# A change to a kernel

A Trainium2 kernel in raw Bass. Each change is traced through the code before it is run; then its result is given, and at the end why.

## The inputs

From the reference program:

~~~python
kernel_name = 'mk_seq_postln_d1_jaxref_r4_5cb9ad'
_drawn_inputs = setup_inputs
def setup_inputs(seed: int=0):
    np.random.seed(seed)
    _w = jnp.asarray
    def _L0_attn_setup():
        import jax, jax.numpy as jnp
        import numpy as np
        B, S, E, H = (2, 512, 256, 16)
        D = E // H
        key = jax.random.key(seed)
        ks = jax.random.split(key, 8)
        hidden_states = jax.random.normal(ks[0], (B, S, E), dtype=jnp.float32)
        Wq = jax.random.normal(ks[1], (E, E), dtype=jnp.float32) * 0.02
        Wk = jax.random.normal(ks[2], (E, E), dtype=jnp.float32) * 0.02
        Wv = jax.random.normal(ks[3], (E, E), dtype=jnp.float32) * 0.02
        bq = jnp.zeros((E,), jnp.float32)
        bk = jnp.zeros((E,), jnp.float32)
        bv = jnp.zeros((E,), jnp.float32)
        eye = jnp.eye(E, dtype=jnp.float32)
        Wfq = eye + jax.random.normal(ks[4], (E, E), dtype=jnp.float32) * 0.02
        Wfk = eye + jax.random.normal(ks[5], (E, E), dtype=jnp.float32) * 0.02
        bfq = jnp.zeros((E,), jnp.float32)
        bfk = jnp.zeros((E,), jnp.float32)
        return dict(hidden_states=hidden_states, Wq=Wq, bq=bq, Wk=Wk, bk=bk, Wv=Wv, bv=bv, Wfq=Wfq, bfq=bfq, Wfk=Wfk, bfk=bfk)
    _L0_attn_in = _L0_attn_setup()
    def _L0_ffn_setup():
        import jax, jax.numpy as jnp
        import numpy as np
        B, S, D, T = (4, 1024, 256, 8)
        key = jax.random.key(seed)
        k1, k2, k3, k4 = jax.random.split(key, 4)
        x = jax.random.normal(k1, (B, S, D), dtype=jnp.float32)
        tile_sigs = jax.random.normal(k2, (T, D), dtype=jnp.float32)
        bound = 1.0 / np.sqrt(D)
        W = jax.random.uniform(k3, (T, D, D), minval=-bound, maxval=bound, dtype=jnp.float32)
        b = jax.random.uniform(k4, (T, D), minval=-bound, maxval=bound, dtype=jnp.float32)
        return {'x': x, 'tile_sigs': tile_sigs, 'W': W, 'b': b}
    _L0_ffn_in = _L0_ffn_setup()
    _d = {'L0_attn_hidden_states': _L0_attn_in['hidden_states'], 'L0_attn_Wq': _L0_attn_in['Wq'], 'L0_attn_bq': _L0_attn_in['bq'], 'L0_attn_Wk': _L0_attn_in['Wk'], 'L0_attn_bk': _L0_attn_in['bk'], 'L0_attn_Wv': _L0_attn_in['Wv'], 'L0_attn_bv': _L0_attn_in['bv'], 'L0_attn_Wfq': _L0_attn_in['Wfq'], 'L0_attn_bfq': _L0_attn_in['bfq'], 'L0_attn_Wfk': _L0_attn_in['Wfk'], 'L0_attn_bfk': _L0_attn_in['bfk'], 'L0_ffn_tile_sigs': _L0_ffn_in['tile_sigs'], 'L0_ffn_W': _L0_ffn_in['W'], 'L0_ffn_b': _L0_ffn_in['b']}
    _x0 = _d['L0_attn_hidden_states']
    _d['L0_attn_hidden_states'] = jax.random.normal(jax.random.fold_in(jax.random.key(seed), 1), (4, 1024, 256), dtype=_x0.dtype)
    del _x0
    return _d
def setup_inputs(seed=0):
    import zlib
    import numpy as np
    out = dict(_drawn_inputs(seed))
    spreads = {'L0_attn_bq': (0.0, 0.8),
     'L0_attn_bk': (0.0, 0.723),
     'L0_attn_bv': (0.0, 0.1),
     'L0_attn_bfq': (0.0, 0.414),
     'L0_attn_bfk': (0.0, 0.8)}
    factors = {'L0_attn_Wq': 3.13, 'L0_attn_Wfq': 3.15}
    for name, (base, spread) in spreads.items():
        noise = np.random.default_rng([zlib.crc32(name.encode()), seed]).standard_normal(out[name].shape)
        drawn = base * np.exp(spread * noise) if base else spread * noise
        out[name] = jnp.asarray(drawn.astype(out[name].dtype))
    for name, factor in factors.items():
        out[name] = (out[name] * factor).astype(out[name].dtype)
    return out
~~~

## The kernel

This version passes the check below. Parts that the changes do not touch are left out, as marked.

~~~python
from contextlib import ExitStack
import concourse.bass as bass
from concourse import mybir
F32 = mybir.dt.float32
F32R = mybir.dt.float32r
F16 = mybir.dt.float16
I32 = mybir.dt.int32
ALU = mybir.AluOpType
ACT = mybir.ActivationFunctionType
AX = mybir.AxisListType.X
P = 128
HEADS = 16
EPS = 1e-5
BATCH = 8
CHUNK = 4
NT = 32
def front_slot(t):
# ... lines 18 to 25 stand in the diff
    b = t // BATCH
    return max(front_slot(t) + 3, kv_slot(b - 1) + 2 if b else 0)
# ... lines 28 to 65 stand in the diff
    BATCHES = 4
# ... lines 67 to 73 stand in the diff
    ROW = E + 8
    REGION = N + P
    FILL = X * REGION
    WORDS = WORD_FIRST[-1]
    MOST = 24
    WHOLE = float(1 << 23)
    PAIRS = NT // 2
    XT_RING, X_RING, E_RING, ET_RING, Y_RING, XS_RING = 4, 16, 4, 11, 8, 8
    rows = nc.dram_tensor("routed_rows", (FILL + P, ROW), F32, kind="Internal").ap()
    with ExitStack() as ctx:
# ... lines 84 to 105 left out
        before = sb("before", [P, P], F16)
        ones = sb("ones", [P, P], F16)
# ... lines 108 to 119 left out
        filler = sb("filler", [P, ROW])
# ... lines 121 to 142 left out
        x1T = sb("x1T", [P, 2, 2, 2, P])
        best = sb("best", [P, GROUP_MOST])
        is_best = sb("is_best", [P, GROUP_MOST, X])
        first = sb("first", [P, GROUP_MOST])
        onehot = sb("onehot", [P, 2, 1 + GROUP_MOST, X], F16)
        at_row = sb("at_row", [P, GROUP_MOST, X])
# ... lines 149 to 162 left out
        expert_tab = sb("expert_tab", [P, WORDS], I32)
        pad_tab = sb("pad_tab", [P, X], I32)
        xs = sb("xs", [P, XS_RING, ROW])
        xs_id = sb("xs_id", [P, EXPERT_TILES], I32)
        xsT = sb("xsT", [P, 4, 2, P])
        yc = sb("yc", [P, Y_RING, E])
        c_stats = sb("c_stats", [P, EXPERT_TILES, 6])
        c_mv = sb("c_mv", [P, EXPERT_TILES, 2])
        c_lnv = sb("c_lnv", [P, EXPERT_TILES])
        c_rstd = sb("c_rstd", [P, EXPERT_TILES])
        c_nmr = sb("c_nmr", [P, EXPERT_TILES])
        o_sb = sb("o_sb", [P, Y_RING, E])
        assert X ** WORD <= 1 << 24
        low = [ctx.enter_context(nc.psum_tensor(f"bank{i}", [P, 512], F32)) for i in range(3)]
        pair_banks = ctx.enter_context(nc.psum_tensor("pair_banks", [P, 2, 512], F32))
        high = [ctx.enter_context(nc.psum_tensor(f"bank{i}", [P, 512], F32)) for i in range(5, 8)]
        bank = low + [pair_banks[:, i, :] for i in range(2)] + high
        fold_ps, fold_row_ps = bank[2][:, :], bank[6][:, 0:E]
        proj_ps = [bank[i][:, :].rearrange("p (k e) -> p k e", k=2) for i in range(2)]
# ... lines 182 to 197 stand in the diff
        def f_ps(n):
            return bank[f_bank(n)][:, 0:E]
        def xsT_ps(n):
            return bank[xsT_bank(n)][:, 0:E].rearrange("p (c t) -> p c t", c=2)
# ... lines 202 to 212 left out
        eT_ready, eT_saved, ctx_ready = sem("eT_ready"), sem("eT_saved"), sem("ctx_ready")
# ... lines 214 to 216 left out
        x1T_ready, x1T_saved, scored = sem("x1T_ready"), sem("x1T_saved"), sem("scored")
        best_ready, is_best_ready, ranked_best = sem("best_ready"), sem("is_best_ready"), sem("ranked_best")
        first_ready, onehot_ready, rank_ready = sem("first_ready"), sem("onehot_ready"), sem("rank_ready")
        at_row_ready, row_ready, carry_ready = sem("at_row_ready"), sem("row_ready"), sem("carry_ready")
        rows_stored = sems("rows_stored", len(CUTS))
        count_ready, count_read, table_step = sem("count_ready"), sem("count_read"), sem("table_step")
        row_tab_ready, expert_tab_ready = sem("row_tab_ready"), sem("expert_tab_ready")
        pads_ready, pads_stored = sem("pads_ready"), sem("pads_stored")
        xs_loaded, xs_id_saved = sems("xs_loaded", XS_RING), sem("xs_id_saved")
        xsT_ready, xsT_saved = sem("xsT_ready"), sem("xsT_saved")
        f_ready, f_biased, f_stats, f_mv = sem("f_ready"), sem("f_biased"), sem("f_stats"), sem("f_mv")
        f_lnv, f_rstd, f_nmr, f_normed = sem("f_lnv"), sem("f_rstd"), sem("f_nmr"), sem("f_normed")
# ... lines 229 to 238 left out
        def esums(t):
            return t // BATCH * (BATCH - 1) + max(t % BATCH, 1)
        def phase_of(cut_list, t):
            return min(k for k, cut in enumerate(cut_list) if t < cut)
        def expert_phase(n):
            return max(k for k, first_n in enumerate(PHASE_FIRST) if first_n <= n)
        def starts_word(n):
            return (n - PHASE_FIRST[expert_phase(n)]) % WORD == 0
        def load_experts(engine, n):
            k = expert_phase(n)
            engine.wait_ge(expert_tab_ready, k + 1)
            w = WORD_FIRST[k] + (n - PHASE_FIRST[k]) // WORD
            return engine.value_load(expert_tab[0:1, w:w + 1], min_val=0, max_val=X ** WORD - 1)
        def expert_columns(word, n):
            bits, i = X.bit_length() - 1, (n - PHASE_FIRST[expert_phase(n)]) % WORD
            return bass.ds(((word >> (bits * i)) & (X - 1)) * E, E)
        def projected(t):
# ... lines 256 to 269 stand in the diff
        def _(sp):
            def load_xT(c):
                if c >= 2:
                    sp.wait_ge(xTs_ready, CHUNK * (c - 1))
                sp.dma_start(xT_sb[:, c % 2, :, :], halves(xT[:, c * CHUNK * P:(c + 1) * CHUNK * P])
                             ).then_inc(xT_loaded[c % 2], 16)
            def load_x(c):
                ring = X_RING // CHUNK
                if c >= ring:
                    sp.wait_ge(y_ready, CHUNK // 2 * (c - ring + 1))
                sp.dma_start(x_sb[:, c % ring * CHUNK:c % ring * CHUNK + CHUNK, :],
                             x[c * CHUNK * P:(c + 1) * CHUNK * P, :].rearrange("(t p) e -> p t e", p=P)
                             ).then_inc(x_loaded[c % ring], 16)
            sp.dma_start(w_raw[:, 0], halves(Wk)).then_inc(wk_loaded, 16)
            sp.dma_start(w_raw[:, 1], halves(WfkT)).then_inc(wk_loaded, 16)
            load_xT(0)
            sp.dma_start(w_raw[:, 2], halves(Wq)).then_inc(wq_loaded, 16)
            sp.dma_start(w_raw[:, 3], halves(WfqT)).then_inc(wq_loaded, 16)
# ... lines 288 to 290 left out
            sp.dma_start(sigs[:, :, :], halves(sigsT)).then_inc(sigs_loaded, 16)
            sp.dma_start(wvT_sb[:, :, :], halves(WvT)).then_inc(wv_loaded, 16)
            sp.dma_start(bv_row[:, :], in_all(bv)).then_inc(wv_loaded, 16)
            for c in range(2, NT // CHUNK):
                load_xT(c)
                load_x(c)
                if c == 3:
                    for h in range(2):
                        sp.dma_start(w_sb[:, h, :].rearrange("p (x e) -> p x e", x=X),
                                     W[:, h * P:(h + 1) * P, :].rearrange("x p e -> p x e")).then_inc(wx_loaded, 16)
                if c == 4:
                    sp.dma_start(bias_sb[:, :], in_all(b.rearrange("x e -> (x e)"))).then_inc(wx_loaded, 16)
            def loaded_rows(table, i, count):
                return nc.values_load_multi_w_load_instructions(
                    table[0:1, i:i + count], engines=[mybir.EngineType.SP], min_val=0, max_val=FILL)[1]
            for k, (first_n, count) in enumerate(zip(PHASE_FIRST, ROW_TILES)):
# ... lines 307 to 327 stand in the diff
        @block.gpsimd
        def _(pool):
            pool.memset(ones[:, :], 1.0).then_inc(ones_ready, 1)
            pool.memset(ident[:, :], 0.0).then_inc(consts, 1)
            pool.memset(head_mask[:, :], 1.0).then_inc(consts, 1)
            pool.memset(before[:, :], 1.0).then_inc(consts, 1)
# ... lines 334 to 339 left out
            pool.memset(taken[:, X:X + 1], float(2 * FILL // P)).then_inc(consts, 1)
# ... lines 341 to 346 left out
            pool.memset(filler[:, :], 0.0).then_inc(consts, 1)
# ... lines 348 to 360 left out
            pool.iota(x1[:, :, E].bitcast(I32), pattern=[[P, NT]], base=0, channel_multiplier=1).then_inc(consts_v, 1)
            pool.dma_start(rows[FILL:FILL + P, :], filler[:, :]).then_inc(fill_stored, 16)
            last_row, last_token = pool.to_reg(FILL + P - 1), pool.to_reg(N - 1)
            pool.wait_ge(consts_v, 7)
            def expert_weights(c):
                pool.wait_ge(wx_loaded, 48)
                v = w_sb[:, c, :].rearrange("p (x e) -> p x e", x=X)[:, :, c * P:(c + 1) * P]
                pool.tensor_tensor(v, v, ident[:, None, :].to_broadcast([P, X, P]), ALU.add).then_inc(w_ready, 1)
            def sum_keys(t):
                b, k = divmod(t, BATCH)
# ... lines 371 to 381 left out
            def scatter_x1(t):
                g = max(g for g in range(len(GROUP_SIZES)) if GROUP_FIRST[g] <= t)
                pool.wait_ge(row_ready, g + 1)
                pool.wait_ge(x1_ready, t + 1)
                pool.indirect_dma_start(
                    out=rows, out_offset=bass.IndirectOffsetOnAxis(ap=row_of[:, t:t + 1], axis=0),
# ... lines 388 to 394 stand in the diff
                    in_=o_sb[:, n % Y_RING, :], in_offset=None, bounds_check=last_token,
                    oob_is_err=False).then_inc(out_stored[n % Y_RING], 16)
            for S in range(SLOTS):
                for t in fronts.get(S - 3, ()):
                    sum_keys(t)
                if S in (36, 38):
# ... lines 401 to 407 stand in the diff
            act.dma_start(b_col[:, 0], bk).then_inc(wk_loaded, 16)
            act.dma_start(bf_row[:, 0], in_all(bfk)).then_inc(wk_loaded, 16)
            act.dma_start(b_col[:, 1], bq).then_inc(wq_loaded, 16)
            act.dma_start(bf_row[:, 1], in_all(bfq)).then_inc(wq_loaded, 16)
            act.preload_act_table_set("natural_log_exp_and_others")
            def save_eT(t):
# ... lines 414 to 416 left out
                act.copy(eT_sb[:, t % ET_RING], eT_ps).then_inc(eT_saved, 1)
# ... lines 418 to 424 left out
            def deviations(p):
# ... lines 426 to 429 left out
            def save_x1T(p):
# ... lines 431 to 433 left out
                act.copy(x1T[:, p % 2], x1T_ps).then_inc(x1T_saved, 1)
            def save_gT(b):
                act.wait_ge(g_done, BATCH * (b + 1))
                if b:
                    act.wait_ge(kv_ready, b)
                act.copy(gT_sb[:, :, :], gT_ps).then_inc(gT_saved, 1)
            def normalise(t):
# ... lines 441 to 453 left out
            def save_xsT(n):
                act.wait_ge(xsT_ready, n + 1)
                if n >= 4:
                    act.wait_ge(f_ready, n - 3)
# ... lines 458 to 499 stand in the diff
                    normalise_expert(n)
        @block.vector
        def _(dve):
            def widen(i, loaded):
                dve.wait_ge(loaded, 64)
                dve.tensor_copy(b_wide[:, i], b_col[:, i, :, None].to_broadcast([P, 2, P])).then_inc(b_widened, 1)
# ... lines 506 to 522 left out
            def tables_start():
                dve.tensor_copy(falling[:, :, :], iota_i[:, None, 0:X].to_broadcast([P, GROUP_MOST, X])).then_inc(prep, 1)
# ... lines 525 to 527 left out
                dve.tensor_scalar(steps[:, :, X + 1], iota_j[:, :], -1.0, None, ALU.mult).then_inc(prep, 1)
# ... lines 529 to 550 left out
            def key_values(b):
                dve.wait_ge(kv_ready, b + 1)
                if b >= 2:
                    dve.wait_ge(ctx_ready, BATCH * (b - 1))
# ... lines 555 to 558 left out
                for h in range(2):
                    dve.scalar_tensor_tensor(out=kv_tmp[:, h, :], in0=bv_row[:, h * P:(h + 1) * P],
                                             scalar=ksum[:, h:h + 1], in1=kv_ps[:, h, :],
                                             op0=ALU.mult, op1=ALU.add).then_inc(kv_biased, 1)
                for h in range(2):
                    dve.tensor_scalar(kvd[:, b % 2, h, P:KVW], head_mask[:, :], ksum[:, h:h + 1], None,
                                      ALU.mult).then_inc(kvd_ready, 1)
                dve.wait_ge(kv_biased, 2 * b + 2)
                dve.tensor_tensor(kvd[:, b % 2, :, 0:P].rearrange("p c (h w) -> p c h w", w=HW),
                                  kv_tmp[:, :, :].rearrange("p c (h w) -> p c h w", w=HW),
                                  head_mask[:, None, :, None].to_broadcast([P, 2, HH, HW]),
                                  ALU.mult).then_inc(kvd_ready, 1)
# ... lines 571 to 573 left out
            def divide(p):
                dve.wait_ge(rden_ready, p + 1)
                dve.tensor_tensor(ctxn[:, p % 2].rearrange("p t (h w) -> p (t h) w", w=HW),
                                  ctx_pair[:, :, :, 0:P],
                                  rden[:, p % 2].rearrange("p t c h -> p (t c h)")[:, :, None]
                                  .to_broadcast([P, 2 * HEADS, HW]), ALU.mult).then_inc(ctxn_ready, 1)
# ... lines 580 to 585 left out
            def statistics(t):
# ... lines 587 to 592 left out
            def shifts(p):
                dve.wait_ge(rstd_ready, p + 1)
                dve.scalar_tensor_tensor(out=nmr[:, pair_of(p)], in0=mv[:, pair_of(p), 0], scalar=-1.0,
                                         in1=rstd[:, pair_of(p)], op0=ALU.mult, op1=ALU.mult).then_inc(nmr_ready, 1)
# ... lines 597 to 606 stand in the diff
                dve.wait_ge(is_best_ready, g + 1)
                dve.tensor_tensor(is_best[:, 0:size, :], is_best[:, 0:size, :], falling[:, 0:size, :],
                                  ALU.mult).then_inc(ranked_best, 1)
                yield
                dve.wait_ge(ranked_best, g + 1)
                dve.tensor_reduce(first[:, 0:size], is_best[:, 0:size, :], AX, ALU.max).then_inc(first_ready, 1)
# ... lines 613 to 615 left out
                    dve.wait_ge(rank_ready, g - 1)
                dve.tensor_tensor(hot, falling[:, 0:size, :], first[:, 0:size, None].to_broadcast([P, size, X]),
                                  ALU.is_equal).then_inc(onehot_ready, 1)
# ... lines 619 to 625 stand in the diff
                                      AX, ALU.add).then_inc(carry_ready, 1)
                yield
                dve.wait_ge(at_row_ready, g + 1)
                with nc.allow_low_precision(reason="row numbers are whole"):
                    dve.tensor_reduce(row_of[:, GROUP_FIRST[g]:GROUP_FIRST[g] + size], at_row[:, 0:size, :],
                                      AX, ALU.add).then_inc(row_ready, 1)
            table_steps = [0]
            def step(instruction):
# ... lines 634 to 637 left out
            def tables(k):
                J, first_n, last = ROW_TILES[k], PHASE_FIRST[k], k == len(CUTS) - 1
# ... lines 640 to 642 left out
                if last:
                    dve.tensor_scalar(pad_tab[:, :], count_ps, (P - 1) / 2, None, ALU.subtract).then_inc(pads_ready, 1)
                dve.tensor_scalar(tiles[:, 1:1 + X], count_ps, 1.0 / P, WHOLE, ALU.mult, ALU.add).then_inc(count_read, 1)
# ... lines 646 to 667 left out
                dve.tensor_scalar(row_tab[:, first_n:first_n + whole], off_f[:, 0:whole], -float(P), float(FILL),
                                  ALU.mult, ALU.min).then_inc(row_tab_ready, 1)
# ... lines 670 to 679 left out
                step(dve.tensor_reduce(packed_f[:, 0:words], packed[:, 0:whole].rearrange("p (k i) -> p k i", i=WORD),
                                       AX, ALU.add))
# ... lines 682 to 685 left out
                if not last:
                    step(dve.scalar_tensor_tensor(out=untaken[:, :], in0=tile_end[:, 0:X], scalar=float(J),
# ... lines 688 to 690 left out
                    step(dve.scalar_tensor_tensor(out=taken[:, 0:X], in0=tile_end[:, 1:1 + X], scalar=float(J),
# ... lines 692 to 694 left out
            def add_bias(n, word):
                dve.wait_ge(f_ready, n + 1)
                if n >= Y_RING:
                    dve.wait_ge(f_normed, n - Y_RING + 1)
                dve.tensor_tensor(yc[:, n % Y_RING, :], f_ps(n), bias_sb[:, expert_columns(word, n)],
# ... lines 700 to 706 stand in the diff
                dve.wait_ge(f_biased, n + 1)
                dve.bn_stats(c_stats[:, n, :], yc[:, n % Y_RING, :]).then_inc(f_stats, 1)
            def expert_moments(n):
                for i in group_of(n):
                    dve.wait_ge(f_stats, i + 1)
                    last = dve.bn_aggr(c_mv[:, i, :], c_stats[:, i, :])
                last.then_inc(f_mv, 1)
# ... lines 714 to 719 left out
            widen(1, wq_loaded)
            split(1)
            save_fold(1, bq_row)
# ... lines 723 to 754 stand in the diff
                next(routing, None)
                for t in fronts.get(S, ()):
                    if t:
# ... lines 758 to 781 stand in the diff
        def _(pe):
            def fold(i, loaded):
                pe.wait_ge(loaded, 64)
                for c in range(2):
                    for m in range(2):
                        last = pe.matmul(fold_ps[:, c * E:(c + 1) * E], w_raw[:, 2 * i, m, c * P:(c + 1) * P],
                                         w_raw[:, 2 * i + 1, m, :], start=(m == 0), stop=(m == 1))
                last.then_inc(fold_ready, 1)
                pe.wait_ge(b_widened, i + 1)
                for m in range(2):
# ... lines 792 to 801 stand in the diff
                    pe.wait_ge(neg_ready, 2 * (t - 2) + 2)
                for xi, wi in ((0, 0), (0, 1), (1, 0)):
                    for c in range(2):
                        last = pe.matmul(proj_ps[t % 2][:, part, :], xTs[:, t % XT_RING, xi, c, :],
                                         wkq[:, wi, c, part, :], start=(xi + wi + c == 0), stop=((xi, c) == (1, 1)))
                last.then_inc(proj_ready, 1)
            def key_products(t):
                b, k = divmod(t, BATCH)
# ... lines 810 to 816 left out
                for c in range(2):
                    last = pe.matmul(gT_ps[:, c, :], x_sb[:, t % X_RING, c * P:(c + 1) * P], ekn[:, t % E_RING, :],
                                     start=(k == 0 and c == 0), stop=(k == BATCH - 1), skip_group_check=True)
                last.then_inc(g_done, 1)
            def key_values(b):
# ... lines 822 to 828 left out
                pe.wait_ge(esum_ready, (b + 1) * (BATCH - 1))
                for h in range(2):
                    last = pe.matmul(ksum_ps[:, h:h + 1], esum[:, b % 2, h * P:(h + 1) * P], one_col[:, :],
                                     start=True, stop=True)
                last.then_inc(kv_ready, 1)
            def query_transposes(t):
                pe.wait_ge(exp_ready, 2 * t + 2)
                if t:
                    pe.wait_ge(eT_saved, t)
                for c in range(2):
                    last = pe.transpose(eT_ps[:, c, :], eq[:, t % E_RING, c * P:(c + 1) * P], ident[:, :])
                last.then_inc(eT_ready, 1)
            def contexts(t):
                pe.wait_ge(eT_saved, t + 1)
                if t >= 2:
                    pe.wait_ge(ctxn_ready, t // 2)
                if t % BATCH == 0:
                    pe.wait_ge(kvd_ready, 3 * (t // BATCH + 1))
                for h in range(2):
                    last = pe.matmul(ctx_pair[:, t % 2, h, :], eT_sb[:, t % ET_RING, h, :],
                                     kvd[:, t // BATCH % 2, h, :], start=True, stop=True)
                last.then_inc(ctx_ready, 1)
            def token_transposes(p):
                pe.wait_ge(x1_ready, 2 * p + 2)
                if p:
                    pe.wait_ge(x1T_saved, p)
                for t in range(2):
                    for c in range(2):
                        last = pe.transpose(x1T_ps[:, t, c, :], x1[:, 2 * p + t, c * P:(c + 1) * P], ident[:, :])
                last.then_inc(x1T_ready, 1)
            def scores(p):
                g = max(g for g in range(len(GROUP_SIZES)) if GROUP_FIRST[g] <= 2 * p)
# ... lines 861 to 874 stand in the diff
                size = GROUP_SIZES[g]
                hot = onehot[:, g % 2]
                pe.wait_ge(onehot_ready, g + 1)
                if g == 0:
# ... lines 879 to 889 stand in the diff
                pe.wait_ge(carry_ready, g + 1)
                pe.wait_ge(at_row_ready, g + 1)
                pe.matmul(count_ps, ones[:, :], onehot[:, 1 - g % 2, 0, :], start=True, stop=False)
                pe.matmul(count_ps, ones[:, :], rounding[:, 1 if k == len(CUTS) - 1 else 0, :],
                          start=False, stop=True).then_inc(count_ready, 1)
            def expert_transposes(n):
                pe.wait_ge(xs_loaded[n % XS_RING], 16 * (n // XS_RING + 1))
# ... lines 897 to 901 left out
                elif xsT_bank(n) == 2:
                    pe.wait_ge(eT_saved, NT)
                else:
                    pe.wait_ge(ctxn_ready, PAIRS)
                for c in range(2):
                    last = pe.transpose(xsT_ps(n)[:, c, :], xs[:, n % XS_RING, c * P:(c + 1) * P], ident[:, :])
                last.then_inc(xsT_ready, 1)
            def expert_products(n, word):
# ... lines 910 to 913 left out
                elif f_bank(n) < 2:
                    pe.wait_ge(neg_ready, 2 * NT)
                else:
                    pe.wait_ge(ctxn_ready, PAIRS)
                for c in range(2):
                    last = pe.matmul(f_ps(n), xsT[:, n % 4, c, :], w_sb[:, c, expert_columns(word, n)],
# ... lines 920 to 926 stand in the diff
            pe.wait_ge(fold_saved, 2)
            fold(1, wq_loaded)
            pe.wait_ge(fold_saved, 4)
# ... lines 930 to 933 left out
            for S in range(SLOTS):
                for t in fronts.get(S, ()):
                    if t:
                        project(t, slice(0, 2))
                for t in gs.get(S, ()):
                    key_products(t)
# ... lines 940 to 961 stand in the diff
def kernel(**inputs):
    import numpy as np
    import concourse.bacc as bacc
    from concourse.bass_utils import run_bass_kernel_spmd
    a = {k.split("_", 2)[2]: np.asarray(v) for k, v in inputs.items()}
    B, S, E = a["hidden_states"].shape
# ... lines 968 to 984 left out
~~~

## The check

Each version is built for the chip and then run in the instruction-level simulator with its race detector on. The run must end, and the outputs must be finite and agree with the reference within bounds. A version can fail by a data race, a semaphore race, a deadlock, NaN or inf, wrong values, a read of memory that it has not written, or a refusal by the build. The simulator fills memory that was never written with NaN and refuses most reads of bytes that still belong to an earlier tile.

## Change 1, to the kernel above

~~~diff
--- before.py
+++ after.py
@@ -18,8 +18,15 @@
     return 2 * t
 def pair_slot(p):
     return 4 * p + 20
+LAGS = {
+    "even_context": 1, "odd_context": 3, "division": 4, "addition": 5, "statistics": 6, "deviations": 7,
+    "normalise": 8, "transposes": 9, "save": 10, "scores": 11, "route": 12, "rank": 13, "place": 14,
+    "scatter": 15, "count": 15, "tables": 16,
+}
+def step_slot(step, p):
+    return pair_slot(p) + LAGS[step]
 def ctx_slot(t):
-    return pair_slot(t // 2) + (1 if t % 2 == 0 else 3)
+    return step_slot("odd_context" if t % 2 else "even_context", t // 2)
 def kv_slot(b):
     return front_slot(BATCH * b + BATCH - 1) + 5
 def g_slot(t):
@@ -28,38 +35,60 @@
 GROUP_SIZES = [8, 4, 4, 4, 4, 4, 4]
 GROUP_FIRST = [sum(GROUP_SIZES[:g]) for g in range(len(GROUP_SIZES))]
 GROUP_MOST = max(GROUP_SIZES)
-def group_slot(g):
-    return pair_slot((GROUP_FIRST[g] + GROUP_SIZES[g]) // 2 - 1)
+def group_slot(step, g):
+    return step_slot(step, (GROUP_FIRST[g] + GROUP_SIZES[g]) // 2 - 1)
 CUTS = [16, 24, 28, 32]
 ROW_TILES = [8, 8, 4, 19]
 PHASE_FIRST = [sum(ROW_TILES[:k]) for k in range(len(CUTS))]
 WORD = 8
 WORD_FIRST = [sum(-(-c // WORD) for c in ROW_TILES[:k]) for k in range(len(CUTS) + 1)]
 EXPERT_TILES = 39
+THREE_BANKS = 12
 GROUP = 4
 CUT_GROUP = [max(g for g in range(len(GROUP_SIZES)) if GROUP_FIRST[g] < c) for c in CUTS]
-EARLY_SLOT = 72
-PACED = 12
 SLOTS = 150
+WARM = [8, 5, 7]
+PHASE_SLOT = [72, 88, 100, 104]
+PHASE_STEP = [2, 1.5, 1, 1]
+PHASE_GROUP = [4, 4, 4, 4]
+SAVE, PRODUCT, BIAS = [1, 1, 1, 1], [2, 2, 2, 2], [3, 3, 3, 3]
+STATS, DEVIATION, NORM = [4, 4, 4, 4], [1, 1, 1, 1], [1, 1, 1, 1]
+EXPERT_PHASE = [k for k, count in enumerate(ROW_TILES) for _ in range(count)]
 def c_slot(n):
-    return EARLY_SLOT + 2 * n if n < PACED else EARLY_SLOT + 2 * PACED + n - PACED
+    k = EXPERT_PHASE[n]
+    return PHASE_SLOT[k] + int(PHASE_STEP[k] * (n - PHASE_FIRST[k]))
+EXPERT_GROUPS = [min(PHASE_GROUP[k], count - i) for k, count in enumerate(ROW_TILES)
+                 for i in range(0, count, PHASE_GROUP[k])]
+EXPERT_GROUP_FIRST = [sum(EXPERT_GROUPS[:g]) for g in range(len(EXPERT_GROUPS))]
+def group_index(n):
+    return max(g for g in range(len(EXPERT_GROUPS)) if EXPERT_GROUP_FIRST[g] <= n)
 def group_of(n):
-    return range(n - n % GROUP, min(n - n % GROUP + GROUP, EXPERT_TILES))
+    g = group_index(n)
+    return range(EXPERT_GROUP_FIRST[g], EXPERT_GROUP_FIRST[g] + EXPERT_GROUPS[g])
 def ends_group(n):
     return n == group_of(n)[-1]
 def group_cols(n):
     return slice(group_of(n)[0], group_of(n)[-1] + 1)
-NORM_SLOTS = []
-for _n in range(EXPERT_TILES):
-    _slot = c_slot(group_of(_n)[-1]) + 6 + (_n % GROUP) * (2 if _n < PACED - GROUP else 1)
-    NORM_SLOTS.append(max([_slot] + [other + 1 for other in NORM_SLOTS[-1:]]))
+def expert_slot(lags, n):
+    return c_slot(n) + lags[EXPERT_PHASE[n]]
+def deviation_slot(n):
+    return expert_slot(STATS, group_of(n)[-1]) + DEVIATION[EXPERT_PHASE[n]]
 def norm_slot(n):
-    return NORM_SLOTS[n]
+    return deviation_slot(n) + NORM[EXPERT_PHASE[n]] + n - group_of(n)[0]
+OUT_LAG = [0, 0, 0, 0]
+def out_slot(n):
+    return norm_slot(n) + OUT_LAG[EXPERT_PHASE[n]]
 def at(slot_of, count, lag=0):
     out = {}
     for i in range(count):
         out.setdefault(slot_of(i) + lag, []).append(i)
     return out
+def at_step(step):
+    return at(lambda p: step_slot(step, p), NT // 2)
+def at_expert(lags):
+    return at(lambda n: expert_slot(lags, n), EXPERT_TILES)
+def at_group(step):
+    return at(lambda g: group_slot(step, g), len(GROUP_SIZES))
 def build(nc, x, xT, Wq, Wk, WfqT, WfkT, WvT, bq, bk, bv, bfq, bfk, sigsT, W, b, out):
     N, E = x.shape
     X = W.shape[0]
@@ -67,7 +96,7 @@
     assert NT == N // P == BATCHES * BATCH and E == 2 * P
     assert EXPERT_TILES == (N + X * (P - 1)) // P == sum(ROW_TILES)
     for cut, first, count in zip(CUTS[:-1], PHASE_FIRST, ROW_TILES):
-        assert first + count <= (cut * P - X * (P - P // P) + X - 1) // P
+        assert first + count <= (cut * P - X * (P - 1) + P - 1) // P
     HW = E // HEADS
     HH = HEADS // 2
     KVW = P + HH
@@ -182,16 +211,16 @@
         eT_ps = bank[2][:, 0:E].rearrange("p (c t) -> p c t", c=2)
         ctx_pair = pair_banks[:, :, 0:2 * KVW].rearrange("p t (h e) -> p t h e", h=2)
         x1T_ps = bank[5][:, :].rearrange("p (t c n) -> p t c n", t=2, c=2)
-        score_ps = bank[6][:, 0:GROUP_MOST * X].rearrange("p (t e) -> p t e", t=GROUP_MOST)
-        rank_ps = bank[6][:, GROUP_MOST * X:2 * GROUP_MOST * X].rearrange("p (t e) -> p t e", t=GROUP_MOST)
-        count_ps = bank[6][:, 2 * GROUP_MOST * X:2 * GROUP_MOST * X + X]
+        route_ps = bank[6][:, 0:4 * GROUP_MOST * X].rearrange("p (k t e) -> p k t e", k=4, t=GROUP_MOST)
+        score_ps, rank_ps = [route_ps[:, i] for i in range(2)], [route_ps[:, 2 + i] for i in range(2)]
+        count_ps = bank[6][:, 4 * GROUP_MOST * X:4 * GROUP_MOST * X + X]
         gT_ps = bank[7][:, :].rearrange("p (c e) -> p c e", c=2)
         kv_ps = bank[7][:, 0:E].rearrange("p (h e) -> p h e", h=2)
         ksum_ps = bank[7][:, E:E + 2]
         def f_bank(n):
-            return n % 2 if n < PHASE_FIRST[-1] else (0, 1, 3)[n % 3]
+            return n % 2 if n < THREE_BANKS else (0, 1, 3)[n % 3]
         def xsT_bank(n):
-            return (2, 7)[n % 2] if n < PHASE_FIRST[-1] else (2, 7, 4)[n % 3]
+            return (2, 7)[n % 2] if n < THREE_BANKS else (2, 7, 4)[n % 3]
         def last_in_bank(bank_of, n):
             same = [m for m in range(n) if bank_of(m) == bank_of(n)]
             return same[-1] if same else None
@@ -256,14 +285,21 @@
             return t + 2 if t else 1
         splits = at(front_slot, NT, -3)
         fronts, ctxs = at(front_slot, NT), at(ctx_slot, NT)
-        pairs = at(pair_slot, PAIRS)
-        groups = at(group_slot, len(GROUP_SIZES))
+        divisions, additions = at_step("division"), at_step("addition")
+        pair_stats, pair_deviations = at_step("statistics"), at_step("deviations")
+        normals, transposes = at_step("normalise"), at_step("transposes")
+        saves, pair_scores = at_step("save"), at_step("scores")
+        routes, group_ranks, places = at_group("route"), at_group("rank"), at_group("place")
         gs, kvs = at(g_slot, NT), at(kv_slot, BATCHES)
-        tiles_c, norms_c = at(c_slot, EXPERT_TILES), at(norm_slot, EXPERT_TILES)
-        cut_at = {group_slot(g): k for k, g in enumerate(CUT_GROUP)}
+        tiles_c, saves_c = at(c_slot, EXPERT_TILES), at_expert(SAVE)
+        products_c, biases_c, stats_c = at_expert(PRODUCT), at_expert(BIAS), at_expert(STATS)
+        norms_c, outs_c = at(norm_slot, EXPERT_TILES), at(out_slot, EXPERT_TILES)
+        deviations_c = at(deviation_slot, EXPERT_TILES)
+        count_at = {group_slot("count", g): k for k, g in enumerate(CUT_GROUP)}
+        tables_at = {group_slot("tables", g): k for k, g in enumerate(CUT_GROUP)}
         def scatter_slot(t):
             g = max(g for g in range(len(GROUP_SIZES)) if GROUP_FIRST[g] <= t)
-            return group_slot(g) + 15 + t - GROUP_FIRST[g]
+            return group_slot("scatter", g) + t - GROUP_FIRST[g]
         scatters = at(scatter_slot, NT)
         block = ctx.enter_context(nc.Block())
         @block.sync
@@ -307,21 +343,21 @@
                 last = k == len(CUTS) - 1
                 if last:
                     sp.wait_ge(pads_ready, 1)
-                    for e in range(0, X, GROUP):
-                        for end in loaded_rows(pad_tab, e, GROUP):
-                            sp.dma_start(rows[bass.ds(end, P), :], filler[:, :]).then_inc(pads_stored, 16)
+                    for end in loaded_rows(pad_tab, 0, GROUP):
+                        sp.dma_start(rows[bass.ds(end, P), :], filler[:, :]).then_inc(pads_stored, 16)
                 sp.wait_ge(row_tab_ready, k + 1)
                 for n in range(first_n, first_n + count):
-                    if n % GROUP == 0:
+                    i = (n - first_n) % GROUP
+                    if i == 0:
                         start = loaded_rows(row_tab, n, GROUP)
                     if n == first_n:
                         sp.wait_ge(rows_stored[k], 16 * (CUTS[k] - (CUTS[k - 1] if k else 0)))
                         if last:
                             sp.wait_ge(pads_stored, 16 * X)
                             sp.wait_ge(fill_stored, 16)
-                    if n >= XS_RING and n % GROUP == 0:
-                        sp.wait_ge(xs_id_saved, n // GROUP - XS_RING // GROUP + 1)
-                    sp.dma_start(xs[:, n % XS_RING, :], rows[bass.ds(start[n % GROUP], P), :]
+                    if n >= XS_RING:
+                        sp.wait_ge(xs_id_saved, group_index(n - XS_RING) + 1)
+                    sp.dma_start(xs[:, n % XS_RING, :], rows[bass.ds(start[i], P), :]
                                  ).then_inc(xs_loaded[n % XS_RING], 16)
             for slot in range(Y_RING):
                 sp.wait_ge(out_stored[slot], 16 * len(range(slot, EXPERT_TILES, Y_RING)))
@@ -388,7 +424,7 @@
                     in_=x1[:, t, :], in_offset=None, bounds_check=last_row,
                     oob_is_err=False).then_inc(rows_stored[phase_of(CUTS, t)], 16)
             def scatter_out(n):
-                pool.wait_ge(xs_id_saved, n // GROUP + 1)
+                pool.wait_ge(xs_id_saved, group_index(n) + 1)
                 pool.wait_ge(f_normed, n + 1)
                 pool.indirect_dma_start(
                     out=out, out_offset=bass.IndirectOffsetOnAxis(ap=xs_id[:, n:n + 1], axis=0),
@@ -401,7 +437,7 @@
                     expert_weights((S - 36) // 2)
                 for t in scatters.get(S, ()):
                     scatter_x1(t)
-                for n in norms_c.get(S, ()):
+                for n in outs_c.get(S, ()):
                     scatter_out(n)
         @block.scalar
         def _(act):
@@ -458,42 +494,54 @@
                 act.copy(xsT[:, n % 4], xsT_ps(n)).then_inc(xsT_saved, 1)
                 if ends_group(n):
                     first_n, last_n = group_of(n)[0], group_of(n)[-1]
-                    act.copy(xs_id[:, group_cols(n)],
+                    wrap = last_n - last_n % XS_RING
+                    if first_n < wrap:
+                        act.copy(xs_id[:, first_n:wrap], xs[:, first_n % XS_RING:XS_RING, E].bitcast(I32))
+                        first_n = wrap
+                    act.copy(xs_id[:, first_n:last_n + 1],
                              xs[:, first_n % XS_RING:last_n % XS_RING + 1, E].bitcast(I32)).then_inc(xs_id_saved, 1)
             def expert_deviations(n):
                 cols = group_cols(n)
-                act.wait_ge(f_mv, n // GROUP + 1)
+                act.wait_ge(f_mv, group_index(n) + 1)
                 act.activation(c_lnv[:, cols], c_mv[:, cols, 1], ACT.Ln, bias=eps[:, 0:1]).then_inc(f_lnv, 1)
-                act.wait_ge(f_lnv, n // GROUP + 1)
+                act.wait_ge(f_lnv, group_index(n) + 1)
                 act.activation(c_rstd[:, cols], c_lnv[:, cols], ACT.Exp, scale=-0.5).then_inc(f_rstd, 1)
             def normalise_expert(n):
                 slot = n % Y_RING
-                act.wait_ge(f_nmr, n // GROUP + 1)
+                act.wait_ge(f_nmr, group_index(n) + 1)
                 if n >= Y_RING:
                     act.wait_ge(out_stored[slot], 16 * (n // Y_RING))
                 act.activation(o_sb[:, slot, :], yc[:, slot, :], ACT.Identity, scale=c_rstd[:, n:n + 1],
                                bias=c_nmr[:, n:n + 1]).then_inc(f_normed, 1)
+            def store_pads():
+                act.wait_ge(pads_ready, 1)
+                ends = nc.values_load_multi_w_load_instructions(
+                    pad_tab[0:1, GROUP:X], engines=[mybir.EngineType.Activation], min_val=0, max_val=FILL)[1]
+                for end in ends:
+                    act.dma_start(rows[bass.ds(end, P), :], filler[:, :]).then_inc(pads_stored, 16)
             act.wait_ge(consts_v, 7)
             for S in range(SLOTS):
-                for p in pairs.get(S - 7, ()):
+                for p in pair_deviations.get(S, ()):
                     deviations(p)
                 for t in fronts.get(S - 1, ()):
                     scale_keys(t)
                 for t in fronts.get(S - 3, ()):
                     save_eT(t)
-                for p in pairs.get(S - 10, ()):
+                for p in saves.get(S, ()):
                     save_x1T(p)
                 for b in kvs.get(S + 1, ()):
                     save_gT(b)
-                for p in pairs.get(S - 8, ()):
+                for p in normals.get(S, ()):
                     normalise(2 * p)
                     normalise(2 * p + 1)
                 for t in fronts.get(S, ()):
                     key_exponents(t)
                     query_exponents(t)
-                for n in tiles_c.get(S - 1, ()):
+                if S == group_slot("tables", CUT_GROUP[-1]):
+                    store_pads()
+                for n in saves_c.get(S, ()):
                     save_xsT(n)
-                for n in tiles_c.get(S - 5, ()):
+                for n in deviations_c.get(S, ()):
                     if ends_group(n):
                         expert_deviations(n)
                 for n in norms_c.get(S, ()):
@@ -597,10 +645,10 @@
             def route(g):
                 size, hot = GROUP_SIZES[g], onehot[:, g % 2, 1:1 + GROUP_SIZES[g], :]
                 dve.wait_ge(scored, (GROUP_FIRST[g] + size) // 2)
-                dve.tensor_reduce(best[:, 0:size], score_ps[:, 0:size, :], AX, ALU.max).then_inc(best_ready, 1)
+                dve.tensor_reduce(best[:, 0:size], score_ps[g % 2][:, 0:size, :], AX, ALU.max).then_inc(best_ready, 1)
                 yield
                 dve.wait_ge(best_ready, g + 1)
-                dve.tensor_tensor(is_best[:, 0:size, :], score_ps[:, 0:size, :],
+                dve.tensor_tensor(is_best[:, 0:size, :], score_ps[g % 2][:, 0:size, :],
                                   best[:, 0:size, None].to_broadcast([P, size, X]),
                                   ALU.is_equal).then_inc(is_best_ready, 1)
                 yield
@@ -619,7 +667,7 @@
             def place(g):
                 size, hot = GROUP_SIZES[g], onehot[:, g % 2, 1:1 + GROUP_SIZES[g], :]
                 dve.wait_ge(rank_ready, g + 1)
-                dve.tensor_tensor(at_row[:, 0:size, :], rank_ps[:, 0:size, :], hot, ALU.mult).then_inc(at_row_ready, 1)
+                dve.tensor_tensor(at_row[:, 0:size, :], rank_ps[g % 2][:, 0:size, :], hot, ALU.mult).then_inc(at_row_ready, 1)
                 with nc.allow_low_precision(reason="whole numbers below 2048 are exact"):
                     dve.tensor_reduce(onehot[:, 1 - g % 2, 0, :],
                                       onehot[:, g % 2, 0:1 + size, :].rearrange("p t x -> p x t"),
@@ -700,7 +748,7 @@
                                   ALU.add).then_inc(f_biased, 1)
             def expert_shifts(n):
                 cols = group_cols(n)
-                dve.wait_ge(f_rstd, n // GROUP + 1)
+                dve.wait_ge(f_rstd, group_index(n) + 1)
                 dve.scalar_tensor_tensor(out=c_nmr[:, cols], in0=c_mv[:, cols, 0], scalar=-1.0,
                                          in1=c_rstd[:, cols], op0=ALU.mult, op1=ALU.mult).then_inc(f_nmr, 1)
             def expert_statistics(n):
@@ -723,32 +771,36 @@
             dve.wait_ge(fold_saved, 4)
             routing, table, word = iter(()), iter(()), None
             for S in range(SLOTS):
-                for g in groups.get(S - 12, ()):
+                for g in routes.get(S, ()):
                     routing = route(g)
-                for g in groups.get(S - 14, ()):
+                for g in places.get(S, ()):
+                    for _ in routing:
+                        pass
                     routing = place(g)
-                if S - 16 in cut_at:
-                    table = tables(cut_at[S - 16])
+                if S in tables_at:
+                    for _ in table:
+                        pass
+                    table = tables(tables_at[S])
                 for t in fronts.get(S - 1, ()):
                     key_scale(t)
                 for b in kvs.get(S - 1, ()):
                     key_values(b)
-                for p in pairs.get(S - 4, ()):
+                for p in divisions.get(S, ()):
                     denominators(p)
                 next(routing, None)
-                for p in pairs.get(S - 4, ()):
+                for p in divisions.get(S, ()):
                     divide(p)
                 next(routing, None)
                 next(table, None)
                 for t in splits.get(S, ()):
                     if t >= 2:
                         split(t)
-                for p in pairs.get(S - 5, ()):
+                for p in additions.get(S, ()):
                     add_tokens(p)
                 next(routing, None)
-                for p in pairs.get(S - 7, ()):
+                for p in pair_deviations.get(S, ()):
                     shifts(p)
-                for p in pairs.get(S - 6, ()):
+                for p in pair_stats.get(S, ()):
                     statistics(2 * p)
                     statistics(2 * p + 1)
                 next(table, None)
@@ -758,24 +810,24 @@
                         maximum(t, 0)
                     maximum(t, 1)
                 next(routing, None)
-                for p in pairs.get(S - 6, ()):
+                for p in pair_stats.get(S, ()):
                     moments(p)
                 next(table, None)
                 if S == 1:
                     signs()
                     tables_start()
-                if S - 16 == group_slot(CUT_GROUP[-1]):
+                if S == group_slot("tables", CUT_GROUP[-1]):
                     for _ in table:
                         pass
-                for n in tiles_c.get(S - 3, ()):
+                for n in biases_c.get(S, ()):
                     if starts_word(n):
                         word = load_experts(dve, n)
                     add_bias(n, word)
-                for n in tiles_c.get(S - 4, ()):
+                for n in stats_c.get(S, ()):
                     expert_statistics(n)
                     if ends_group(n):
                         expert_moments(n)
-                for n in tiles_c.get(S - 5, ()):
+                for n in deviations_c.get(S, ()):
                     if ends_group(n):
                         expert_shifts(n)
         @block.tensor
@@ -792,10 +844,9 @@
                     last = pe.matmul(fold_row_ps, b_wide[:, i, m, :], w_raw[:, 2 * i + 1, m, :],
                                      start=(m == 0), stop=(m == 1))
                 last.then_inc(fold_ready, 1)
-            def keep_warm(count):
+            def keep_warm(count, into):
                 for _ in range(count):
-                    pe.matmul(bank[2][:, :], ones[:, :], ones[:, None, :].to_broadcast([P, 4, P]),
-                              start=True, stop=True)
+                    pe.matmul(into, ones[:, :], ones[:, None, :].to_broadcast([P, 4, P]), start=True, stop=True)
             def project(t, part):
                 pe.wait_ge(xTs_ready, t + 1)
                 if t >= 2:
@@ -861,14 +912,14 @@
                 pe.wait_ge(x1T_saved, p + 1)
                 if p == 0:
                     pe.wait_ge(sign_ready, 1)
-                if g:
-                    pe.wait_ge(at_row_ready, g)
-                counted = len([k for k in range(len(CUTS)) if group_slot(CUT_GROUP[k]) + 15 < pair_slot(p) + 11])
+                if g >= 2:
+                    pe.wait_ge(at_row_ready, g - 1)
+                counted = len([k for k in range(len(CUTS)) if group_slot("count", CUT_GROUP[k]) < step_slot("scores", p)])
                 if counted:
                     pe.wait_ge(count_read, counted)
                 for t in range(2):
                     for c in range(2):
-                        last = pe.matmul(score_ps[:, 2 * p + t - GROUP_FIRST[g], :], x1T[:, p % 2, t, c, :],
+                        last = pe.matmul(score_ps[g % 2][:, 2 * p + t - GROUP_FIRST[g], :], x1T[:, p % 2, t, c, :],
                                          sign[:, c, :], start=(c == 0), stop=(c == 1))
                 last.then_inc(scored, 1)
             def ranks(g):
@@ -879,11 +930,11 @@
                     pe.wait_ge(prep, 5)
                 else:
                     pe.wait_ge(carry_ready, g)
-                pe.matmul(rank_ps[:, 0:size, :], before[:, :], hot[:, 1:1 + size, :], start=True, stop=False)
+                pe.matmul(rank_ps[g % 2][:, 0:size, :], before[:, :], hot[:, 1:1 + size, :], start=True, stop=False)
                 for i in range(size - 1):
-                    pe.matmul(rank_ps[:, i + 1:size, :], ones[:, :],
+                    pe.matmul(rank_ps[g % 2][:, i + 1:size, :], ones[:, :],
                               hot[:, 1 + i:2 + i, :].to_broadcast([P, size - 1 - i, X]), start=False, stop=False)
-                pe.matmul(rank_ps[:, 0:size, :], ones[:, :], hot[:, 0:1, :].to_broadcast([P, size, X]),
+                pe.matmul(rank_ps[g % 2][:, 0:size, :], ones[:, :], hot[:, 0:1, :].to_broadcast([P, size, X]),
                           start=False, stop=True).then_inc(rank_ready, 1)
             def counts(k):
                 g = CUT_GROUP[k]
@@ -920,7 +971,7 @@
                                      start=(c == 0), stop=(c == 1))
                 last.then_inc(f_ready, 1)
             pe.wait_ge(ones_ready, 1)
-            keep_warm(9)
+            keep_warm(9, bank[2][:, :])
             fold(0, wk_loaded)
             pe.wait_ge(fold_saved, 1)
             project(0, 0)
@@ -940,22 +991,30 @@
                 for t in fronts.get(S - 3, ()):
                     query_transposes(t)
                 for t in ctxs.get(S, ()):
+                    if t == NT - BATCH:
+                        pe.wait_ge(eT_saved, NT)
+                        keep_warm(WARM[0], bank[2][:, :])
                     contexts(t)
-                for p in pairs.get(S - 9, ()):
+                for p in transposes.get(S, ()):
                     token_transposes(p)
-                for p in pairs.get(S - 11, ()):
+                for p in pair_scores.get(S, ()):
                     scores(p)
                 for b in kvs.get(S, ()):
                     key_values(b)
-                for g in groups.get(S - 13, ()):
+                for g in group_ranks.get(S, ()):
                     ranks(g)
-                if S - 15 in cut_at:
-                    counts(cut_at[S - 15])
+                if S in count_at:
+                    counts(count_at[S])
                 for n in tiles_c.get(S, ()):
                     if n == 0:
                         pe.wait_ge(w_ready, 2)
+                    if n == PHASE_FIRST[-1]:
+                        keep_warm(WARM[2], bank[5][:, :])
                     expert_transposes(n)
-                for n in tiles_c.get(S - 2, ()):
+                for n in products_c.get(S, ()):
+                    if S == group_slot("tables", CUT_GROUP[-1]):
+                        pe.wait_ge(x1T_saved, PAIRS)
+                        keep_warm(WARM[1], bank[5][:, :])
                     if starts_word(n):
                         word = load_experts(pe, n)
                     expert_products(n, word)
~~~

### Trace

1. The diff, in order.
 - The slot helpers become LAGS tables. `group_slot` takes a step. Expert slots come from PHASE_SLOT, PHASE_STEP and the lag lists.
 - `THREE_BANKS = 12` replaces PHASE_FIRST[-1] = 20 in `f_bank` and `xsT_bank`. The row-count assert changes.
 - `score_ps` and `rank_ps` become two buffers each, all in bank 6. `count_ps` moves to columns 256 to 263.
 - SP stores pads 0 to 3 and ACT stores pads 4 to 7. The `xs_id_saved` waits use `group_index`.
 - The `xs_id` copy may be split at a ring wrap.
 - DVE drains the old generator before it starts `place` or `tables`.
 - `scores` waits on `at_row_ready` one group less.
 - `keep_warm` gets a target and three uses: banks 2, 5 and 5.

2. Assert, X = 8. Cut 16: (2048 - 1016 + 127)//128 = 9 against 8. Cut 24: 2183//128 = 17 against 16. Cut 28: 2695//128 = 21 against 20. Each holds, and the bound is the ceiling of the smallest possible number of whole tiles.

3. Groups. ROW_TILES 8, 8, 4, 19 give 4,4 | 4,4 | 4 | 4,4,4,4,3, so `group_index(n)` equals n//4. The split copy needs `first_n < wrap`. Group 4..7 has wrap 0 and group 8..11 has wrap 8, so the split never runs. The last load, `row_tab` 36:40, starts where it did before.

4. Expert slots.
 - Phase 0: 72, 74 .. 86.
 - Phase 1: 88, 89, 91, 92, 94, 95, 97, 98.
 - Phase 2: 100 to 103.
 - Phase 3: 104 to 122.
 - Norm slots: 84-87, 92-95, 98-101, 104-107, 109-112, 113-116, ending at 130, below SLOTS = 150.

5. Could `add_bias` wait on a norm issued too late? It needs `f_normed` n-7.
 - n = 12 is at 97 and norm 4 at 92.
 - n = 20 is at 107 and norm 12 at 104.
 - n = 24 is at 111 and norm 16 at 109.
 - n = 31 is at 118 and norm 23 at 116.

 Every producer lies in an earlier slot.

6. Table readiness. The cut groups are 2, 4, 5 and 6, with tables at slots 64, 80, 88 and 96. Products of phases 0 to 3 begin at 74, 90, 102 and 106. Table 1 is drained at 88 and table 2 at 96, and table 3 is drained inside slot 96. DVE passes through these before its own `load_experts` at 91, 103 and 107. Phase 0 has ten slots, with three `next` calls in each; the yield count lies in omitted lines, but the drain at 80 follows PE's product only in slot number. DVE itself meets bias 0 at 75, and the yields are unchanged from a version with the same 64 and 72 starts.

7. xs loads. n = 8 needs `xs_id_saved` 1. n = 16 needs 3, from save(11) in slot 93. n = 20 needs 4, from save(15) in slot 99, before transpose 20 at 104. The last rows it waits for come from scatters at 95 to 98, before pool's later output scatters. No cycle appears.

8. Pads. ACT at 96 waits `pads_ready`; DVE issues that instruction in slot 96 after `counts` on PE in slot 95, which waits for place(6) from 94. ACT and SP together give 8 × 16 = 128, exactly `16 * X`. The full sum is the only wait printed, so mixed issuers cannot satisfy it early. The filler is in place for ACT through the constant waits and the DVE chain that leads to `pads_ready`, though part of that chain is omitted. The pad regions are the same as before.

9. THREE_BANKS. n = 12 takes banks 0 and 2, last used by n = 10. n = 13 takes 1 and 7, last used by 11. n = 14 takes 3 and 4 for the first time and meets `pe.wait_ge(ctxn_ready, PAIRS)`. The last divide is in slot 84, and n = 14 starts at 97. The reuse waits stand in omitted lines that go by `last_in_bank`.

10. Warm matmuls. At t = 24 (slot 69) PE waits `eT_saved` 32. query_transposes(31) was issued in slot 65, and ET_RING = 11 needs contexts(20), in slot 61. No deadlock, and the bank 2 reader is finished. At slot 96 n = 12 is the product; `x1T_saved` 16 closes bank 5, whose last save is in slot 90. At slot 104 the bank is PE's alone. The operand is 4 × 128 = 512 columns, one bank.

11. Score and rank buffers. Scores of g ≥ 2 wait `at_row_ready` g-1, so DVE has finished with group g-2 in both halves. ranks(g) follows on PE. Each rank accumulation is issued without another matmul between, so a `start` of a score cannot clear its bits midway. Bytes are ordered.

12. What of the bank itself? place(0) reads bank 6 in slot 46 and scores(4), group 1, writes bank 6 in slot 47 at other columns. The removed `at_row_ready` wait ordered them before. scores(4) now depends on `x1T_saved` 5, which traces back to DVE shifts(4) in slot 43, and its PE neighbours trace to about slot 45. Nothing printed orders the pair. The Trainium skill (PSUM page) says TensorE and VectorE on one bank and quadrant at once collide, even in disjoint columns. A real overlap would need PE to lead DVE by a slot: place is one slot earlier, 46 against 47, then 54 against 55 and 62 against 63. The access is short and the lags separate the two, but no semaphore does.

13. `counts` still waits `at_row_ready` g+1, and `scores` still waits `count_read`; the slots are 63, 79, 87 and 95, with the same-slot scores before `counts`. The onehot carry is overwritten only after a later `rank_ready`, which follows `counts` on PE.

14. Weighing. Slots, rings, tables and byte-level buffers close. The riskiest access is `score_ps[g % 2]` written beside DVE's read of the other half of bank 6. `pe.wait_ge(at_row_ready, g - 1)` closes it for bytes, while for the bank only the slot spacing keeps the two apart. A pass is somewhat likelier, with a bank conflict as the leading alternative.

Verdict before the run: it passes the check (chance of passing: 57 in 100).

### Result

The version failed with a data race.

~~~text
PsumBankConflict: PSUM bank conflict (core 0): PE WRITE(bank6) and the earlier DVE READ(bank6) both use PSUM bank 6, partitions 0-31, and nothing orders them: the earlier instruction is DVE instruction #241 and engine PE is only synchronized with DVE instructions through #237.
Prior Instruction I-2431 : DVE TensorTensor wait:S[rank_ready]>=1 out=[dt.float32@at_row_set:[[64, 128], [1, 64]]] in=[dt.float32@bank6_set+128:[[512, 128], [1, 64]], dt.float16@onehot_set+8:[[144, 128], [1, 64]]] op=AluOpType.mult  update:S[at_row_ready]++1
Current Instruction I-4188 :  PE Matmult wait:S[x1T_saved]>=5 out=[dt.float32@bank6_set+64:[[512, 128], [1, 8]]] in=[dt.float32@sign_set:[[16, 128], [1, 8]], dt.float32@x1T_set:[[1024, 128], [1, 128]]] start_tensor_calc=True stop_tensor_calc=False tile_size=(128, 128) tile_position=(0, 0) 
~~~

## Trying a fix

Step 12 found this: I-2431 is place(0) reading bank 6, and I-4188 is scores(4), whose `x1T_saved` 5 wait reaches DVE only through #237, short of #241. The relaxed `at_row_ready` wait set it off. With no spare bank, scores of group g must wait for place(g-1).

~~~diff
--- before.py
+++ after.py
@@ -913,6 +913,6 @@
                 if p == 0:
                     pe.wait_ge(sign_ready, 1)
-                if g >= 2:
-                    pe.wait_ge(at_row_ready, g - 1)
+                if g:
+                    pe.wait_ge(at_row_ready, g)
                 counted = len([k for k in range(len(CUTS)) if group_slot("count", CUT_GROUP[k]) < step_slot("scores", p)])
                 if counted:
~~~

The wait covers every DVE read of both score and rank halves through group g-1; `count_read` still covers the counts. Ranks wait on `onehot_ready`, after the score reads. Each place lies one slot before the next group's first scores, 46 against 47, so no cycle appears. What remains is a second fault in the warm matmuls, the earlier three-bank rotation or pads stored by two engines; those close on printed lines, though some reuse waits are left out. Chance of passing: 85 in 100.

The patched version passed the check.

The run confirms that the one wait, with nothing else changed, ends the conflict; the patched version was not run on a chip. It is a cure and keeps both buffers, which share one bank, though with this wait back no access needs the second halves. What it gives up is the overlap that the looser wait allowed: scores of group g may no longer start while DVE still reads the ranks of group g - 1.

## Why change 1 failed

The rule comes from the message and from the Trainium skill's PSUM page: order two engines by bank x quadrant, not by address. Before the change, `pe.wait_ge(at_row_ready, g)` made each group's scores follow the previous group's rank read, and so its score reads too.

On a chip nothing stalls the PE. If the accesses overlap, the page gives `PSUM_COLLISION` and wrong read data. Overlap is possible, not certain; not run.

The trace in hindsight. Step 12 found the exact pair, the dropped wait and the bank rule. It then set the finding aside with "the lags separate the two, but no semaphore does". Step 14 repeated that and forecast a pass. The assumption was that slot spacing counts as order. Slots fix only the issue order within each engine's stream; the stated check includes a race detector, and the step had already written that nothing printed orders the pair. That was enough to forecast a failure.

Step 11, "Bytes are ordered", is true but answers the wrong unit for PSUM. The patched version passes with the stricter wait restored, which agrees with steps 5, 6 and 9 on the slots, the tables and the bank rotation.

To carry over. When a double buffer is made from columns of one PSUM bank and a cross-engine wait is loosened to suit, check that every pair of accesses by different engines to the same quadrant of that bank is still ordered by semaphores, directly or through a chain. Slot distance in the issue loops orders nothing between engines.
